# A change to a kernel

A Trainium2 kernel in raw Bass. Each change is traced through the code before it is run; then its result is given, and at the end why.

## The inputs

From the reference program:

~~~python
kernel_name = 'mk_flamingo_gated_d2_seqx_r4_414dc5'
~~~

The reference program's inputs, by name, type and shape:

~~~text
x: float32 [8, 112, 256]
ctx_768: float32 [8, 375, 192]
g_xattn: float32 [2]
g_ffn: float32 [2]
L0_xattn_Wq: float32 [256, 256]
L0_xattn_bq: float32 [256]
L0_xattn_Wk: float32 [192, 256]
L0_xattn_bk: float32 [256]
L0_xattn_Wv: float32 [192, 256]
L0_xattn_bv: float32 [256]
L0_xattn_Wo: float32 [256, 256]
L0_xattn_bo: float32 [256]
L0_ffn_ln_gamma: float32 [256]
L0_ffn_ln_beta: float32 [256]
L0_ffn_abel_w: float32 [256, 256]
L0_ffn_abel_b: float32 [256]
L0_ffn_moe_gate_w: float32 [256, 8]
L0_ffn_moe_gate_b: float32 [8]
L0_ffn_ew1: float32 [8, 256, 512]
L0_ffn_eb1: float32 [8, 512]
L0_ffn_ew2: float32 [8, 512, 256]
L0_ffn_eb2: float32 [8, 256]
L0_ffn_gens: float32 [3, 256, 256]
L0_ffn_gc_w: float32 [512, 1]
L0_ffn_gc_b: float32 [1]
L1_xattn_Wq: float32 [256, 1024]
L1_xattn_Wk: float32 [192, 1024]
L1_xattn_Wv: float32 [192, 1024]
L1_xattn_Wo: float32 [1024, 256]
L1_xattn_bo: float32 [256]
L1_xattn_q_down: float32 [256, 32]
L1_xattn_q_up: float32 [32, 1024]
L1_xattn_q_alpha: float32 [1]
L1_xattn_k_down: float32 [192, 32]
L1_xattn_k_up: float32 [32, 1024]
L1_xattn_k_alpha: float32 [1]
L1_xattn_v_down: float32 [192, 32]
L1_xattn_v_up: float32 [32, 1024]
L1_xattn_v_alpha: float32 [1]
L1_xattn_o_down: float32 [1024, 32]
L1_xattn_o_up: float32 [32, 256]
L1_xattn_o_alpha: float32 [1]
L1_xattn_Wk_ipa: float32 [192, 1024]
L1_xattn_Wv_ipa: float32 [192, 1024]
L1_ffn_Wg_s: float32 [512, 256]
L1_ffn_Wu_s: float32 [512, 256]
L1_ffn_Wd_s: float32 [256, 512]
L1_ffn_Wg: float32 [8, 512, 256]
L1_ffn_Wu: float32 [8, 512, 256]
L1_ffn_Wd: float32 [8, 256, 512]
L1_ffn_Wr: float32 [8, 256]
L1_ffn_rb: float32 [8]
~~~

## The kernel

This version passes the check below. Parts that the changes do not touch are left out, as marked.

~~~python
from contextlib import ExitStack
import concourse.bass as bass
from concourse import mybir
F32 = mybir.dt.float32
F16 = mybir.dt.float16
U32 = mybir.dt.uint32
ALU = mybir.AluOpType
ACT = mybir.ActivationFunctionType
AX = mybir.AxisListType
B, S, C = 8, 112, 256
KV, CKV = 375, 192
H = 16
K2 = CKV - 128
CHUNK = 125
NCH = KV // CHUNK
T = B * S
HT = T // 2
E = 8
FF = 512
NM = FF // 128
WS = 64.0
CLAMP = 10000.0
EPS = 1e-5
IPA = 4
ORG = KV - IPA
# ... lines 26 to 31 stand in the diff
_at = 0
for _n, _l in (("bq", C), ("bo0", C), ("abel_b", C), ("gate_b", E), ("bo1", C), ("rb", E)):
    ROW[_n] = (_at, _l)
    _at += _l
ROWS = _at
# ... lines 37 to 43 stand in the diff
DOWN_N, UP_N = C + 2 * 256 + 1024, 3 * 1024 + C
STAGES, CHUNK_N = 3, 2048
LN_SMALL = 7
class Layer:
    def __init__(self, index, dim):
        self.index, self.dim = index, dim
        self.width = H * dim
        self.tiles = self.width // 128
        self.qt = min(4, self.tiles)
        self.per_tile = 128 // dim
        self.vw = min(512, self.width)
        self.grouped = 512 // (2 * dim)
        self.groups = H // self.grouped
        self.keys = KV if index == 0 else ORG
# ... lines 58 to 60 left out
        self.v_units = [("v", c, w) for c in range(NCH) for w in range(self.width // self.vw)]
        self.i_units = [("i",)] if index else []
        self.front = self.q_units + self.k_units + self.i_units + self.v_units
        self.out = [("t", g) for g in range(nq)] + [("o",)]
        if index == 0:
            at = {0: 0, 1: 3, 2: 5, 3: 7, 4: 9, 5: 11}
            out_at = {0: 5, 1: 8}
# ... lines 68 to 73 stand in the diff
        for n, u in enumerate(self.out):
            self.steps[out_at[n]].append(("out", u))
    def units(self, kinds):
        n, found = 0, []
        for h in range(H):
# ... lines 79 to 85 left out
def build(nc, a, out):
    ctx = ExitStack()
    with ctx:
        def sb(name, shape, dt=F32):
            return ctx.enter_context(nc.sbuf_tensor(name, shape, dt))
        def sem(name):
            return ctx.enter_context(nc.semaphore(name))
        X = sb("X", [S, B, C])
# ... lines 94 to 99 left out
        W0 = sb("W0", [128, 2, PA0_N], F16)
        WKV0 = sb("WKV0", [128, 4, 2 * C], F16)
        RW = sb("RW", [1, 2, ROWS], F16)
        W1 = sb("W1", [128, 2, 8 * 1024], F16)
        qz = sb("qz", [128, 2, 2, H, S], F16)
        KT = sb("KT", [128, 12288], F16)
# ... lines 106 to 120 stand in the diff
        ones16 = sb("ones16", [1, 512], F16)
        os16 = sb("os16", [1, S], F16)
        zero16 = sb("zero16", [1, 128], F16)
        iota8 = sb("iota8", [S, E])
        nm = sb("nm", [S, 4])
        sums = sb("sums", [S, 2, H])
# ... lines 127 to 146 left out
        KI = sb("KI", [128, 2, 8, B * IPA], F16)
        zi = sb("zi", [S, 3, H, IPA])
        pn = sb("pn", [S, 2, H, IPA])
# ... lines 150 to 156 stand in the diff
        vi_dram = nc.dram_tensor("vi_scratch", [B * IPA, 2, 1024], F16).ap()
        kT = [[KT[:, (2 * p + q) * 3000:(2 * p + q + 1) * 3000].rearrange("p (t k) -> p t k", t=8)
               for q in range(2)] for p in range(2)]
        MW = KT[:, :].rearrange("p (u q n) -> p u q n", u=2, q=2)
        VF = V[:, :, :, :, :].rearrange("p a b c d -> p (a b c d)")
# ... lines 162 to 172 left out
            return W0[:, q, o + k * n:o + (k + 1) * n]
        def row(name, q):
            o, n = ROW[name]
# ... lines 176 to 182 stand in the diff
            ipa_mm ipa_hi ipa_lo ipa_stored ipa_ctx ffn ffn_rest mix halves0 halves1""".split()
        s = {n: sem(n) for n in names}
# ... lines 185 to 191 stand in the diff
                s[f"{n}_{L}"] = sem(f"{n}_{L}")
        for n in "e_mm e_hi e_lo e_f e_in".split():
            s[n] = sem(n)
        layers = [Layer(0, 16), Layer(1, 64)]
        LD = VF[0:3 * RANK, 0:DOWN_N + UP_N]
        LO, at = {}, 0
# ... lines 198 to 226 left out
        def context_cut(dst, j):
            hi = dst[:, 0, j * 2048:(j + 1) * 2048]
            return hi, [(slice(0, 128), 0, 1024, dst[:, 1, j * 2048:j * 2048 + 1024]),
                        (slice(K2, 128), 1024, 1024, hi[K2:128, 1024:2048])]
        for name, j, kk, cols, dn, up in [("q", 0, 256, 1024, "qd", "qu"), ("k", 1, 256, 1024, "kd", "ku"),
# ... lines 232 to 238 left out
            hi = W1[:, 0, j * 2048:(j + 1) * 2048]
            hi, lo = context_cut(W1, j) if name in "kv" else \
# ... lines 241 to 359 left out
        def psum_out(L, group, h):
            c = (h % L.grouped) * 2 * L.dim
            return OBK[group % 2][0:S, c:c + 2 * L.dim].rearrange("p (q d) -> p q d", q=2)
# ... lines 363 to 396 left out
        def front_done(L, bv, bs, which):
            F, U, _, _ = counts(L)
            last = {"q": len(L.q_units), "k": len(L.q_units) + len(L.k_units),
                    "i": len(L.q_units) + len(L.k_units) + len(L.i_units), "v": len(L.front)}[which]
            if isinstance(bs, int) and bs == 0:
                return last
            if bs == 1 and isinstance(bv, int):
                return F + last
            number = {("front", u) if kind == "front" else ("out", u): n
                      for _, kind, u, n in L.units(("front", "out"))}
            u = L.front[last - 1]
            inner = number[("front", u)] + 1
            return 2 * F + (bv - 2) * U + inner
# ... lines 410 to 418 left out
        def attention_tensor(pe, L):
# ... lines 420 to 427 left out
            def unit(kind, u, n, ns, bv, bs, behind=1):
                bank = GB[ns % 2]
                if ns >= 2:
                    pe.wait_ge(g_free, n - 1)
                if u[0] == "q":
                    for t in range(L.qt):
                        i = 0
                        for k in range(2):
                            for qa, qb in PARTS:
                                mm = pe.matmul(bank[:, t * S:(t + 1) * S], wq(qa, k, u[1] * 4 + t),
# ... lines 438 to 440 left out
                        if l == 0:
                            for q in range(2):
                                mm = pe.matmul(bank[:, t * S:(t + 1) * S], row("bq", q)[:, t * 128:(t + 1) * 128],
                                               ones16[:, 0:S], start=False, stop=(q == 1))
                elif u[0] == "k":
                    pairs = context_products(kv, kj, slice(u[1] * 128, (u[1] + 1) * 128),
                                             lambda q, k: cT[:, q, k, bass.ds(bv * KV, L.keys)])
                    for i, (w, c) in enumerate(pairs):
                        mm = pe.matmul(bank[:, 0:L.keys], w, c, start=(i == 0), stop=(i == 4))
                elif u[0] == "v":
                    m = min(CHUNK, L.keys - u[1] * CHUNK)
                    pairs = context_products(kv, kj + 1, slice(u[2] * L.vw, (u[2] + 1) * L.vw),
                                             lambda q, k: cT[:, q, k, bass.ds(bv * KV + u[1] * CHUNK, m)])
                    for i, (w, c) in enumerate(pairs):
                        mm = pe.matmul(bank[0:m, 0:L.vw], c, w, start=(i == 0), stop=(i == 4))
                elif u[0] == "i":
                    pe.wait_ge(g_free, front_done(L, bv, bs, "q"))
                    for h in range(H):
                        dst = bank[0:S, h * 2 * IPA:(h + 1) * 2 * IPA].rearrange("p (q j) -> p q j", q=2)
                        for qa in range(2):
                            mm = pe.matmul(dst, qz[:, bs % 2, qa, h, :], KI[:, :, h // 2, bass.ds(bv * IPA, IPA)],
                                           start=(qa == 0), stop=(qa == 1))
                elif u[0] == "t":
                    if u[1] == 0:
                        pe.wait_ge(s[f"o_rd{l}"], (bv + 1) * L.groups)
                    for j in range(L.qt):
                        c0 = (u[1] * 4 + j) * 128
                        mm = pe.transpose(bank[:, j * S:(j + 1) * S], OB[:, c0:c0 + 128], identf[0:S, 0:S])
                else:
                    pe.wait_ge(g_free, n - behind + 1)
                    i, last = 0, 3 * L.tiles - 1
                    for t in range(L.tiles):
                        for qa, qb in PARTS:
                            pe.matmul(bank[0:S, 0:C], OT[:, qa, t, :], wo(qb, t), start=(i == 0), stop=False)
                            i += 1
# ... lines 476 to 546 stand in the diff
        def q_cuts(L, u, bs):
            for side in range(2):
                r = slice(64 * side, 64 * side + 64)
                h0 = 8 * u[1] + side
                yield (r, lambda q, r=r, h0=h0: qz[r, bs % 2, q, h0:h0 + 7:2, :])
        def attention_scalar(act, L):
            l = L.index
            g_mm, g_hi = s[f"g_mm{l}"], s[f"g_hi{l}"]
            def unit(kind, u, n, ns, bv, bs):
                if not acts(u):
                    return
# ... lines 558 to 565 stand in the diff
                                           ACT.Copy, scale=QSCALE[1])
                        if side:
                            x.then_inc(g_hi, 1)
                elif u[0] == "k":
                    act.activation(kT[bs % 2][0][:, u[1], 0:L.keys], bank[:, 0:L.keys], ACT.Copy,
                                   scale=1.0 / WS).then_inc(g_hi, 1)
                elif u[0] == "v":
                    m = min(CHUNK, L.keys - u[1] * CHUNK)
                    act.activation(V[0:m, bs % 2, 0, u[1], u[2] * 512:u[2] * 512 + L.vw], bank[0:m, 0:L.vw],
                                   ACT.Copy, scale=1.0 / WS).then_inc(g_hi, 1)
                else:
                    g = u[1]
# ... lines 578 to 615 stand in the diff
                    ipa_exp(0, 0)
            batch("first", 0, 0)
            with act.Fori(0, (B - 2) // 2) as r:
                b = r * 2 + 1
# ... lines 620 to 627 stand in the diff
            l = L.index
            g_mm, g_hi, g_free = s[f"g_mm{l}"], s[f"g_hi{l}"], s[f"g_free{l}"]
            step = ALU.mult, ALU.subtract
            def unit(kind, u, n, ns, nh, bv, bs):
                bank = GB[ns % 2]
                if acts(u):
                    dve.wait_ge(g_hi, nh + 1)
# ... lines 635 to 643 stand in the diff
                                                     QSCALE[1], dst(0), *step)
                elif u[0] == "k":
                    x = dve.scalar_tensor_tensor(kT[bs % 2][1][:, u[1], 0:L.keys], bank[:, 0:L.keys], 1.0 / WS,
                                                 kT[bs % 2][0][:, u[1], 0:L.keys], *step)
                elif u[0] == "v":
                    m = min(CHUNK, L.keys - u[1] * CHUNK)
                    c = slice(u[2] * 512, u[2] * 512 + L.vw)
                    x = dve.scalar_tensor_tensor(V[0:m, bs % 2, 1, u[1], c], bank[0:m, 0:L.vw], 1.0 / WS,
                                                 V[0:m, bs % 2, 0, u[1], c], *step)
                elif u[0] == "t":
                    t = slice(u[1] * L.qt, (u[1] + 1) * L.qt)
                    x = dve.scalar_tensor_tensor(OT[:, 1, t, :],
                                                 bank[:, 0:L.qt * S].rearrange("p (t n) -> p t n", t=L.qt), 1.0,
                                                 OT[:, 0, t, :], *step)
                elif u[0] == "o":
                    xb = X[:, bass.ds(bv, 1), :]
                    x = dve.scalar_tensor_tensor(xb, bank[0:S, 0:C].rearrange("p (a n) -> p a n", a=1),
                                                 tgs[:, l:l + 1], xb, ALU.mult, ALU.add)
                else:
                    sc = zi[:, 2, :, :]
                    if bs >= 1:
                        dve.wait_ge(s["ipa_pn1"], bv)
                    dve.tensor_reduce(sc, bank[0:S, 0:H * 2 * IPA].rearrange("p (h q j) -> p h j q", h=H, q=2),
                                      AX.X, ALU.add).then_inc(s["ipa_sc1"], 1)
                    dve.wait_ge(s["ipa_sc1"], bv + 1)
                    dve.tensor_reduce(si[:, 0, :], sc, AX.X, ALU.max).then_inc(s["ipa_m1"], 1)
                    dve.wait_ge(s["ipa_m1"], bv + 1)
                    dve.tensor_tensor(zi[:, 0, :, :], sc, bc(si[:, 0, :].unsqueeze(2), [S, H, IPA]),
                                      ALU.subtract).then_inc(s["ipa_z1"], 1)
                    dve.wait_ge(s["ipa_z1"], bv + 1)
                    x = dve.tensor_copy(si[:, 0, 0:1], si[:, 0, 1:2])
                x.then_inc(g_free, 1)
            def ipa_rest(bv, bs):
                dve.wait_ge(s["ipa_e1"], bv + 1)
                dve.tensor_reduce(si[:, 1, :], zi[:, 1, :, :], AX.X, ALU.add).then_inc(s["ipa_s1"], 1)
                dve.wait_ge(s["ipa_s1"], bv + 1)
# ... lines 680 to 712 stand in the diff
                halves = OBK[gs % 2][0:S, :].rearrange("p (h q d) -> p h q d", h=L.grouped, q=2)
                ob = OB[:, g * 256:(g + 1) * 256].rearrange("p (h d) -> p h d", h=L.grouped)
                dve.tensor_copy(ob, halves[:, :, 0, :]).then_inc(s[f"halves{l}"], 1)
                dve.wait_ge(s[f"halves{l}"], 2 * group + 1)
                dve.tensor_tensor(ob, ob, halves[:, :, 1, :], ALU.add).then_inc(s[f"halves{l}"], 1)
                dve.wait_ge(s[f"halves{l}"], 2 * group + 2)
                dve.wait_ge(s[f"r_done{l}"], group + 1)
                dve.scalar_tensor_tensor(ob, ob, OS if l else 1.0,
                                         bc(rinv[:, heads].unsqueeze(2), [S, L.grouped, L.dim]),
# ... lines 722 to 743 stand in the diff
                    ipa_rest(0, 0)
            batch("first", 0, 0)
            with dve.Fori(0, (B - 2) // 2) as r:
                b = r * 2 + 1
# ... lines 748 to 783 stand in the diff
                b = r * 2 + 1
                patches(b, 1)
                patches(b + 1, 2)
            patches(B - 1, B - 1)
# ... lines 788 to 800 stand in the diff
                pairs = context_products(WI1, 0, slice(t * 128, (t + 1) * 128), lambda q, k: ci_sb[:, q, k, :])
                for i, (w, c) in enumerate(pairs):
                    mm = pe.matmul(GB[0][:, t * B * IPA:(t + 1) * B * IPA], w, c, start=(i == 0), stop=(i == 4))
            mm.then_inc(s["ipa_mm"], 1)
            for w in range(2):
                if w:
                    pe.wait_ge(s["ipa_lo"], 1)
                pairs = context_products(WI1, 1, slice(w * 512, (w + 1) * 512), lambda q, k: ci_sb[:, q, k, :])
                for i, (weight, c) in enumerate(pairs):
                    mm = pe.matmul(GB[1 - w][0:B * IPA, :], c, weight, start=(i == 0), stop=(i == 4))
                mm.then_inc(s["ipa_mm"], 1)
        def ipa_scalar(act):
            act.wait_ge(s["ipa_mm"], 1)
            act.activation(KI[:, 0, :, :].rearrange("p t n -> p (t n)"), GB[0][:, 0:8 * B * IPA], ACT.Copy,
                           scale=1.0 / WS).then_inc(s["ipa_hi"], 1)
# ... lines 816 to 829 left out
        def router_tensor(pe, l, turned):
            name, bias = ("gate", "gate_b") if l == 0 else ("router1", "rb")
            pe.wait_ge(s["ln_tlo"], turned)
            for b in range(B):
# ... lines 834 to 839 left out
                for q in range(2):
                    mm = pe.matmul(dst, ones16[:, 0:S], row(bias, q), start=False, stop=(q == 1))
            mm.then_inc(s[f"rt_mm_{l}"], 1)
        def router_scalar(act, l):
# ... lines 844 to 846 left out
            else:
                act.wait_ge(s["rt_mm_1"], 1)
                act.activation(lg[:, :, :], pb[4][0:S, 0:B * E].rearrange("p (b e) -> p b e", b=B), ACT.Sigmoid,
                               scale=1.0 / WS).then_inc(s["rt_lg_1"], 1)
# ... lines 851 to 897 left out
            def turn(ev, es, first, last):
                for kind, d, half in expert_order(es, first, last):
                    work(kind, ev + d, es + d, half)
# ... lines 901 to 913 left out
        SUM = [pb[4:6], pb[6:8]]
# ... lines 915 to 1135 left out
        EU = []
# ... lines 1137 to 1141 left out
        KEPT = [n for n, (kind, g, t) in enumerate(EU) if kind == "square" or (kind == "horner" and t == 1)]
        F0 = len(chunks0)
        W1ST, W1END = F0 + LORA_CHUNKS, F0 + LORA_CHUNKS + 4
        order = [("cut", n, j) for n in range(F0, W1ST) for j in range(len(lo_pieces(n)))]
# ... lines 1146 to 1281 left out
        def mix_vector(dve):
# ... lines 1283 to 1297 left out
            dve.tensor_tensor(zz[:, 0, :], zz[:, 0, :], zz[:, 2, :], ALU.add).then_inc(s["mix"], 1)
# ... lines 1299 to 1301 left out
            for b in range(B):
                dve.scalar_tensor_tensor(X[:, b, :], Z[:, b, :], zz[:, 2, b:b + 1], X[:, b, :], ALU.mult,
                                         ALU.add).then_inc(s["ffn"], 1)
# ... lines 1305 to 1314 left out
        def _(sp):
            sp.dma_start(X[:, :, :], a["x"].rearrange("b s c -> s b c")).then_inc(s["x_in"], 16)
            sp.dma_start(tg[:, :], a["gates"].partition_broadcast(S)).then_inc(s["small_in"], 16)
            sp.dma_start(lora_s[:, :], a["alphas"].partition_broadcast(128)).then_inc(s["small_in"], 16)
            sp.dma_start(gam[:, :, :], a["vecs"].partition_broadcast(S)).then_inc(s["small_in"], 16)
            sp.dma_start(b1[:, :, :], a["eb1"]).then_inc(s["small_in"], 16)
            sp.dma_start(gc_b[:, :], a["gc_b"].partition_broadcast(S)).then_inc(s["small_in"], 16)
            chunks_sync(sp, 0, NC0)
            sp.wait_ge(s["g_free0"], G_ALL[0])
            experts_sync(sp, 0, E)
            sp.wait_ge(s["m_lo_0"], 2 * E)
            for j in range(2):
                sp.dma_start(ST[:, j, 0:3 * 512], a["gens"][j, :, :]).then_inc(s["e_in"], 16)
            sp.wait_ge(s["e_f"], 3)
            sp.wait_ge(s["e_lo"], 1)
            sp.wait_ge(s["chunk_lo"], NC0)
            chunks_sync(sp, NC0, NC1)
            sp.wait_ge(s["ipa_lo"], 3)
            for q, part in enumerate((vi_sb, vi_sb2)):
                sp.dma_start(vi_dram[:, q, :], part).then_inc(s["ipa_stored"], 16)
            sp.wait_ge(s["ipa_stored"], 32)
            attention_sync(sp, layers[1])
            sp.wait_ge(s["g_free1"], G_ALL[1])
            experts_sync(sp, 1, E + 1)
            sp.wait_ge(s["ffn"], FFN0 + 4)
            sp.dma_start(out.rearrange("b s c -> s b c"), X[:, :, :]).then_inc(s["x_in"], 16)
            sp.wait_ge(s["x_in"], 32)
        @block.gpsimd
        def _(pool):
            pool.memset(cT[K2:128, 1, 1, :], 1.0).then_inc(s["below_set"], 1)
            pool.wait_ge(s["below_set"], 1)
            pool.memset(identf[:, :], 0.0).then_inc(s["ident_set"], 1)
            pool.wait_ge(s["ident_set"], 1)
            pool.affine_select(out=identf[:, :], in_=identf[:, :], compare_op=ALU.not_equal, fill=1.0, base=0,
                               pattern=[[-1, 128]], channel_multiplier=1).then_inc(s["ident_set"], 1)
            pool.memset(mask[:, :], 1.0).then_inc(s["ident_set"], 1)
            pool.wait_ge(s["ident_set"], 3)
            pool.affine_select(out=mask[:, :], in_=mask[:, :], compare_op=ALU.is_ge, fill=0.0, base=0,
                               pattern=[[-16, 8]], channel_multiplier=1).then_inc(s["ident_set"], 1)
            pool.wait_ge(s["ident_set"], 4)
            pool.affine_select(out=mask[:, :], in_=mask[:, :], compare_op=ALU.is_ge, fill=0.0, base=15,
                               pattern=[[16, 8]], channel_multiplier=-1).then_inc(s["ident_set"], 1)
# ... lines 1357 to 1363 stand in the diff
            pool.wait_ge(s["below_set"], 2)
            experts_gpsimd(pool, 0, E)
            pool.wait_ge(s["ffn"], FFN0)
            pool.memset(qflat, 0.0).then_inc(s["const_set"], 1)
            attention_gpsimd(pool, layers[1])
            experts_gpsimd(pool, 1, E + 1)
        @block.scalar
        def _(act):
            norm_scalar(act, 0)
            act.wait_ge(s["small_in"], 16 * 5)
# ... lines 1374 to 1379 stand in the diff
            experts_scalar(act, 0, E, "first")
            turn_scalar(act, 1)
            router_scalar(act, 0)
# ... lines 1383 to 1391 left out
            act.wait_ge(s["const_set"], 1)
# ... lines 1393 to 1397 left out
            experts_scalar(act, 1, E + 1, "rest")
        @block.vector
        def _(dve):
# ... lines 1401 to 1406 stand in the diff
            turn_vector(dve, 0)
            dve.wait_ge(s["tanh_done"], 1)
            dve.tensor_scalar(tgs[:, 0:1], tg[:, 0:1], 1.0 / WS, None, ALU.mult).then_inc(s["lora_scale"], 1)
# ... lines 1410 to 1414 left out
            dve.wait_ge(s["g_free0"], G_ALL[0])
# ... lines 1416 to 1419 left out
            dve.wait_ge(s["ident_set"], 6)
# ... lines 1421 to 1431 left out
            dve.wait_ge(s["below_set"], 2)
# ... lines 1433 to 1438 left out
            dve.wait_ge(s["const_set"], 1)
# ... lines 1440 to 1450 left out
        def _(pe):
            pe.wait_ge(s["ident_set"], 2)
# ... lines 1453 to 1539 left out
~~~

## The check

Each version is built for the chip and then run in the instruction-level simulator with its race detector on. The run must end, and the outputs must be finite and agree with the reference within bounds. A version can fail by a data race, a semaphore race, a deadlock, NaN or inf, wrong values, a read of memory that it has not written, or a refusal by the build. The simulator fills memory that was never written with NaN and refuses most reads of bytes that still belong to an earlier tile.

## Change 1, to the kernel above

~~~diff
--- before.py
+++ after.py
@@ -26,6 +26,7 @@
 RANK = 32
 HS = 16.0
 OS = 16.0
+NP = H // 2
 SQ, DEG = 2, 8
 PARTS = ((0, 0), (0, 1), (1, 0))
 ROW = {}
@@ -37,7 +38,7 @@
 PA0 = {"Wq": (0, C), "Wo": (2 * C, C), "abel": (4 * C, C), "gate": (6 * C, E), "router1": (6 * C + 2 * E, E)}
 PA0_N = 6 * C + 4 * E
 STAGE_N = 3072
-NORM_LAG = (3, 3)
+NORM_LAG = 2
 FIRST_BETWEEN = 6
 SPLIT_AT = 4
 HB = 4
@@ -68,6 +69,9 @@
         else:
             at = {n: min(15, n) for n in range(len(self.front))}
             out_at = {0: 4, 1: 5, 2: 11}
+        order = [0, 2, 4, 6, 1, 3, 5, 7]
+        self.order = list(range(H)) if index else order + [8 + h for h in order]
+        self.pairs = [self.order[2 * p:2 * p + 2] for p in range(NP)]
         self.steps = [[] for _ in range(H)]
         for n, u in enumerate(self.front):
             self.steps[at[n]].append(("front", u))
@@ -106,15 +110,16 @@
         V = sb("V", [128, 2, 2, NCH, 1024], F16)
         WI1 = KT[:, 0:8192].rearrange("p (q n) -> p q n", q=2)
         flat = ST[:, :, :].rearrange("p a n -> p (a n)")
-        P_ = flat[0:S, 0:2 * KV].rearrange("p (a n) -> p a n", a=2)
-        SC = flat[0:S, 768:768 + 2 * KV].rearrange("p (a n) -> p a n", a=2)
-        OB = flat[0:S, 1536:1536 + 1024]
-        PT = flat[0:CHUNK, 2560:2560 + 2 * NCH * S].bitcast(F16)\
-            .rearrange("p (a q c n) -> p a q c n", a=2, q=2, c=NCH)
-        OT = flat[:, 3328:3328 + 8 * S].bitcast(F16).rearrange("p (q t n) -> p q t n", q=2, t=8)
-        qu = flat[:, 4352:4352 + 4 * S].bitcast(F16).rearrange("p (a q t n) -> p a q t n", a=2, q=2, t=2)
-        mask = sb("mask", [128, 8], F16)
+        P_ = flat[0:S, 0:4 * KV].rearrange("p (a j n) -> p a j n", a=2, j=2)
+        OB = flat[0:S, 1504:1504 + 1024]
+        PT = flat[0:CHUNK, 2528:2528 + 4 * NCH * S].bitcast(F16)\
+            .rearrange("p (a j q n) -> p a j q n", a=2, j=2, q=2)
+        OT = flat[:, 3872:3872 + 8 * S].bitcast(F16).rearrange("p (t q n) -> p q t n", q=2, t=8)
+        SC = flat[0:S, 4100:4100 + 4 * KV].rearrange("p (a j n) -> p a j n", a=2, j=2)
+        mask = sb("mask", [128, 8])
+        par = sb("par", [128, 2])
         qflat = qz[:, :, :, :, :].rearrange("p a q h n -> p (a q h n)")
+        qv = qflat[:, 0:16 * S].rearrange("p (a v q t n) -> p a v q t n", a=2, v=2, q=2, t=2)
         hf = qflat[:, 0:8 * HT].bitcast(F32).rearrange("p (a n) -> p a n", a=HB)
         sg = qflat[:, 8 * HT:16 * HT].bitcast(F32).rearrange("p (a n) -> p a n", a=HB)
         identf = sb("identf", [128, 128])
@@ -150,7 +155,10 @@
         si = sb("si", [S, 3, H])
         eb2 = sb("eb2", [E, 2, C], F16)
         zz = sb("zz", [S, 3, B])
-        pb = [ctx.enter_context(nc.psum_tensor(f"pb{i}", [128, 512], F32)) for i in range(8)]
+        SP2 = ctx.enter_context(nc.psum_tensor("sp", [128, 2, 512], F32))
+        TP2 = ctx.enter_context(nc.psum_tensor("tp", [128, 2, 512], F32))
+        pb = [SP2[:, 0, :], SP2[:, 1, :], TP2[:, 0, :], TP2[:, 1, :]] + \
+             [ctx.enter_context(nc.psum_tensor(f"pb{i}", [128, 512], F32))[:, :] for i in range(4, 8)]
         SB_, TB_, OBK, GB = pb[0:2], pb[2:4], pb[4:6], pb[6:8]
         wdB = ZA[:, :, :].rearrange("p b c -> p (b c)")[:, 0:2 * T].rearrange("p (a n) -> p a n", a=2)
         wd_dram = [nc.dram_tensor(f"wd_scratch{l}", [E, 2, HT], F32).ap() for l in range(2)]
@@ -176,7 +184,7 @@
             return RW[0:1, q, o:o + n]
         def bc(ap, shape):
             return ap.broadcast_to(shape)
-        names = """x_in small_in ident_set const_set ones_set below_set eyes_set
+        names = """x_in small_in ident_set par_set const_set ones_set below_set eyes_set
             tanh_done lora_scale
             chunk_lora_mm chunk_added chunk_hi chunk_lo
             ln_stats ln_aggr ln_small ln_sqrt ln_norm ln_tmm ln_thi ln_tlo
@@ -185,7 +193,7 @@
         s["chunk_in"] = [sem(f"chunk_in{i}") for i in range(STAGES)]
         for L in range(2):
             for n in """s_mm clip_done mx_done exp_done t_mm hi_done lo_done pv_mm g_mm g_hi g_free
-                    qz_done o_rd r_done x_up ipa_patch ipa_sc ipa_z ipa_m ipa_e ipa_s ipa_r ipa_pn vi_in""".split():
+                    o_rd r_done x_up ipa_patch ipa_sc ipa_z ipa_m ipa_e ipa_s ipa_r ipa_pn vi_in""".split():
                 s[f"{n}{L}"] = sem(f"{n}{L}")
             for n in """m_in0 m_in1 m_hi m_lo u_mm u_act u_wt u_hf u_hi u_lo d_mm wd_mm wd_act wd_lo wd_out
                     w_in0 w_in1 moved rt_mm rt_lg rt_m8 rt_i8 rt_sm rt_wd rt_act f_mm f_act f_dve""".split():
@@ -476,71 +484,83 @@
                     for q in range(2):
                         mm = pe.matmul(bank[0:S, 0:C], (os16 if l else ones16)[:, 0:S], row(f"bo{l}", q), start=False, stop=(q == 1))
                 mm.then_inc(g_mm, 1)
-            def scores(bv, bs, h):
-                i, st = bv * H + h, bs * H + h
-                if h == 0:
+            def scores(bv, bs, p):
+                i, st = bv * NP + p, bs * NP + p
+                if p == 0:
                     pe.wait_ge(g_free, front_done(L, bv, bs, "k"))
-                    if l == 0:
-                        pe.wait_ge(s["qz_done0"], 4 * bv + 4)
-                if st >= 2:
-                    pe.wait_ge(s["mx_done0"] if l == 0 else s["exp_done1"], i - 1)
+                if st >= 1:
+                    pe.wait_ge(s["mx_done0"] if l == 0 else s["exp_done1"], 2 * i)
                 for n, (qa, qb) in enumerate(PARTS):
-                    mm = pe.matmul(SB_[st % 2][0:S, 0:L.keys], qz[:, bs % 2, qa, h, :],
-                                   kT[bs % 2][qb][:, h // L.per_tile, 0:L.keys], start=(n == 0), stop=(n == 2))
+                    for j, h in enumerate(L.pairs[p]):
+                        if l == 0:
+                            t, r = h // 8, slice(32 * (h % 8 // 2), 32 * (h % 8 // 2) + 32)
+                            q = qv[r, bs % 2, h % 2, qa, t, :]
+                        else:
+                            t, r = h // 2, slice(64 * (h % 2), 64 * (h % 2) + 64)
+                            q = qz[r, bs % 2, qa, h, :]
+                        mm = pe.matmul(SB_[j][0:S, 0:L.keys], q, kT[bs % 2][qb][r, t, 0:L.keys],
+                                       start=(n == 0), stop=(n == 2))
                 mm.then_inc(s[f"s_mm{l}"], 1)
             def turn(i, st):
-                pe.wait_ge(s["exp_done0"] if l == 0 else s["ipa_patch1"], i + 1)
-                if st >= 2:
-                    pe.wait_ge(s[f"lo_done{l}"], i - 1)
-                for c in range(NCH):
-                    mm = pe.transpose(TB_[st % 2][0:CHUNK, c * S:(c + 1) * S],
-                                      P_[:, st % 2, c * CHUNK:(c + 1) * CHUNK], identf[0:S, 0:S])
+                if l == 0:
+                    pe.wait_ge(s["exp_done0"], 2 * i + 2)
+                else:
+                    pe.wait_ge(s["ipa_patch1"], i + 1)
+                if st >= 1:
+                    pe.wait_ge(s[f"lo_done{l}"], i)
+                for j in range(2):
+                    for c in range(NCH):
+                        mm = pe.transpose(TB_[j][0:CHUNK, c * S:(c + 1) * S],
+                                          P_[:, st % 2, j, c * CHUNK:(c + 1) * CHUNK], identf[0:S, 0:S])
                 mm.then_inc(s[f"t_mm{l}"], 1)
-            def weigh(bv, bs, h):
-                i, st = bv * H + h, bs * H + h
-                if h == 0:
+            def weigh(bv, bs, p):
+                i, st = bv * NP + p, bs * NP + p
+                if p == 0:
                     pe.wait_ge(g_free, front_done(L, bv, bs, "v"))
                     if l == 1:
                         pe.wait_ge(s[f"vi_in{bs % 2}"], (bv - bs % 2) * 16 + 32)
-                group, gs = bv * L.groups + h // L.grouped, bs * L.groups + h // L.grouped
-                if h % L.grouped == 0 and gs >= 2:
+                group, gs = bv * L.groups + 2 * p // L.grouped, bs * L.groups + 2 * p // L.grouped
+                if 2 * p % L.grouped == 0 and gs >= 2:
                     pe.wait_ge(s[f"o_rd{l}"], group - 1)
                 pe.wait_ge(s[f"lo_done{l}"], i + 1)
-                for c in range(NCH):
-                    for qa in range(2):
-                        mm = pe.matmul(psum_out(L, gs, h), PT[:, st % 2, qa, c, :],
-                                       V[0:CHUNK, bs % 2, :, c, h * L.dim:(h + 1) * L.dim],
-                                       start=(c == 0 and qa == 0), stop=(c == NCH - 1 and qa == 1))
+                for j, h in enumerate(L.pairs[p]):
+                    for c in range(NCH):
+                        for qa in range(2):
+                            mm = pe.matmul(psum_out(L, gs, h), PT[:, st % 2, j, qa, c * S:(c + 1) * S],
+                                           V[0:CHUNK, bs % 2, :, c, h * L.dim:(h + 1) * L.dim],
+                                           start=(c == 0 and qa == 0), stop=(c == NCH - 1 and qa == 1))
                 mm.then_inc(s[f"pv_mm{l}"], 1)
             def batch(where, bv, bs):
                 todo = unit_numbers(L, where, bv, bs)
                 at = {u: ns for _, kind, u, n, ns, _ in todo if kind == "out"}
                 behind = at[L.out[-1]] - at[L.out[-2]] if at else 1
-                for h in range(H):
-                    scores(bv, bs, h)
-                    if bs or h >= 3:
-                        if h >= 3:
-                            weigh(bv, bs, h - 3)
-                        else:
-                            weigh(bv - 1, bs - 1, H + h - 3)
-                    if bs or h >= 2:
-                        turn(bv * H + h - 2, bs * H + h - 2)
+                for p in range(NP):
+                    if bs or p >= 1:
+                        turn(bv * NP + p - 1, bs * NP + p - 1)
+                    if p >= 2:
+                        weigh(bv, bs, p - 2)
+                    elif bs:
+                        weigh(bv - 1, bs - 1, NP + p - 2)
                     for hh, kind, u, n, ns, _ in todo:
-                        if hh == h:
+                        if hh // 2 == p:
                             d = 1 if kind == "front" else -1
                             unit(kind, u, n, ns, bv + d, bs + d, behind)
+                    if p < NP - 1:
+                        scores(bv, bs, p + 1)
+                    elif where != "last":
+                        scores(bv + 1, bs + 1, 0)
             for _, kind, u, n, ns, _ in prologue_units(L):
                 unit(kind, u, n, ns, 0, 0)
+            scores(0, 0, 0)
             batch("first", 0, 0)
             with pe.Fori(0, (B - 2) // 2) as r:
                 b = r * 2 + 1
                 batch("middle", b, 1)
                 batch("middle", b + 1, 2)
             batch("last", B - 1, B - 1)
-            for i in range(B * H - 2, B * H):
-                turn(i, i)
-                weigh(B - 1, B - 1, i - 1 - (B - 1) * H)
-            weigh(B - 1, B - 1, H - 1)
+            turn(B * NP - 1, B * NP - 1)
+            weigh(B - 1, B - 1, NP - 2)
+            weigh(B - 1, B - 1, NP - 1)
             for _, kind, u, n, ns, _ in tail_units(L):
                 unit(kind, u, n, ns, B - 1, B - 1)
         QSCALE = {0: -0.25 / WS, 1: 0.125 / WS}
@@ -558,8 +578,10 @@
                 bank = GB[ns % 2]
                 act.wait_ge(g_mm, n + 1)
                 if u[0] == "q" and l == 0:
-                    act.activation(qu[:, bs % 2, 0, :, :], bank[:, 0:2 * S].rearrange("p (t n) -> p t n", t=2),
-                                   ACT.Copy, scale=QSCALE[0]).then_inc(g_hi, 1)
+                    for v in range(2):
+                        x = act.activation(qv[:, bs % 2, v, 0, :, :], bank[:, 0:2 * S].rearrange("p (t n) -> p t n", t=2),
+                                           ACT.Copy, scale=par[:, v:v + 1])
+                    x.then_inc(g_hi, 1)
                 elif u[0] == "q":
                     for side, (r, dst) in enumerate(q_cuts(L, u, bs)):
                         x = act.activation(dst(0), bank[r, 0:4 * S].rearrange("p (t n) -> p t n", t=4),
@@ -578,38 +600,41 @@
                     act.activation(OT[:, 0, g * L.qt:(g + 1) * L.qt, :],
                                    bank[:, 0:L.qt * S].rearrange("p (t n) -> p t n", t=L.qt), ACT.Copy)\
                        .then_inc(g_hi, 1)
-            def exps(bv, bs, h):
-                i, st = bv * H + h, bs * H + h
-                act.wait_ge(s["mx_done1"] if l else s["clip_done0"], i + 1)
-                if st >= 2:
+            def exps(bv, bs, p, j):
+                i, st, h = bv * NP + p, bs * NP + p, L.pairs[p][j]
+                if j == 0:
+                    act.wait_ge(s["mx_done1"] if l else s["clip_done0"], i + 1)
+                if st >= 2 and j == 0:
                     act.wait_ge(s[f"t_mm{l}"], i - 1)
-                if h == 0 and bs >= 2:
+                if p == 0 and j == 0 and bs >= 2:
                     act.wait_ge(s[f"o_rd{l}"], (bv - 1) * L.groups)
-                src = SC[:, st % 2, :] if l == 0 else SB_[st % 2][0:S, 0:L.keys]
-                act.activation(P_[:, st % 2, 0:L.keys], src, ACT.Exp, bias=nm[:, st % 4:st % 4 + 1],
+                src = SC[:, st % 2, j, :] if l == 0 else SB_[j][0:S, 0:L.keys]
+                c = 2 * (st % 2) + j
+                act.activation(P_[:, st % 2, j, 0:L.keys], src, ACT.Exp, bias=nm[:, c:c + 1],
                                scale=1.0 if l else -1.0,
                                accum_out=sums[:, bs % 2, h:h + 1]).then_inc(s[f"exp_done{l}"], 1)
             def hi(i, st):
                 act.wait_ge(s[f"t_mm{l}"], i + 1)
                 if st >= 2:
                     act.wait_ge(s[f"pv_mm{l}"], i - 1)
-                act.activation(PT[:, st % 2, 0, :, :], TB_[st % 2][0:CHUNK, 0:NCH * S]
-                               .rearrange("p (c n) -> p c n", c=NCH), ACT.Copy).then_inc(s[f"hi_done{l}"], 1)
+                act.activation(PT[:, st % 2, :, 0, :], TP2[0:CHUNK, :, 0:NCH * S], ACT.Copy)\
+                   .then_inc(s[f"hi_done{l}"], 1)
             def ipa_exp(bv, bs):
                 act.wait_ge(s["ipa_z1"], bv + 1)
                 act.activation(zi[:, 1, :, :], zi[:, 0, :, :], ACT.Exp).then_inc(s["ipa_e1"], 1)
             def batch(where, bv, bs):
                 todo = unit_numbers(L, where, bv, bs)
-                for h in range(H):
-                    if bs or h >= 2:
-                        hi(bv * H + h - 2, bs * H + h - 2)
-                    exps(bv, bs, h)
-                    for hh, kind, u, n, ns, nh in todo:
-                        if hh == h:
-                            d = 1 if kind == "front" else -1
-                            unit(kind, u, n, ns, bv + d, bs + d)
-                            if u[0] == "i":
-                                ipa_exp(bv + d, bs + d)
+                for p in range(NP):
+                    if bs or p >= 1:
+                        hi(bv * NP + p - 1, bs * NP + p - 1)
+                    for j in range(2):
+                        exps(bv, bs, p, j)
+                        for hh, kind, u, n, ns, nh in todo:
+                            if hh == 2 * p + j:
+                                d = 1 if kind == "front" else -1
+                                unit(kind, u, n, ns, bv + d, bs + d)
+                                if u[0] == "i":
+                                    ipa_exp(bv + d, bs + d)
             for _, kind, u, n, ns, nh in prologue_units(L):
                 unit(kind, u, n, ns, 0, 0)
                 if u[0] == "i":
@@ -620,8 +645,7 @@
                 batch("middle", b, 1)
                 batch("middle", b + 1, 2)
             batch("last", B - 1, B - 1)
-            for i in range(B * H - 2, B * H):
-                hi(i, i)
+            hi(B * NP - 1, B * NP - 1)
             for _, kind, u, n, ns, nh in tail_units(L):
                 unit(kind, u, n, ns, B - 1, B - 1)
         def attention_vector(dve, L):
@@ -635,9 +659,10 @@
                 else:
                     dve.wait_ge(g_mm, n + 1)
                 if u[0] == "q" and l == 0:
-                    x = dve.scalar_tensor_tensor(qu[:, bs % 2, 1, :, :],
-                                                 bank[:, 0:2 * S].rearrange("p (t n) -> p t n", t=2), QSCALE[0],
-                                                 qu[:, bs % 2, 0, :, :], *step)
+                    for v in range(2):
+                        x = dve.scalar_tensor_tensor(qv[:, bs % 2, v, 1, :, :],
+                                                     bank[:, 0:2 * S].rearrange("p (t n) -> p t n", t=2),
+                                                     par[:, v:v + 1], qv[:, bs % 2, v, 0, :, :], *step)
                 elif u[0] == "q":
                     for r, dst in q_cuts(L, u, bs):
                         x = dve.scalar_tensor_tensor(dst(1), bank[r, 0:4 * S].rearrange("p (t n) -> p t n", t=4),
@@ -680,33 +705,33 @@
                 dve.reciprocal(si[:, 2, :], si[:, 1, :]).then_inc(s["ipa_r1"], 1)
                 dve.wait_ge(s["ipa_r1"], bv + 1)
                 if bs >= 2:
-                    dve.wait_ge(s["ipa_patch1"], (bv - 1) * H)
+                    dve.wait_ge(s["ipa_patch1"], (bv - 1) * NP)
                 dve.tensor_tensor(pn[:, bs % 2, :, :], zi[:, 1, :, :], bc(si[:, 2, :].unsqueeze(2), [S, H, IPA]),
                                   ALU.mult).then_inc(s["ipa_pn1"], 1)
-            def maxima(bv, bs, h):
-                i, st = bv * H + h, bs * H + h
+            def maxima(bv, bs, p):
+                i, st = bv * NP + p, bs * NP + p
                 dve.wait_ge(s[f"s_mm{l}"], i + 1)
-                src = SB_[st % 2][0:S, 0:L.keys]
+                c = 2 * (st % 2)
                 if l == 0:
                     if st >= 2:
-                        dve.wait_ge(s["exp_done0"], i - 1)
-                    dve.tensor_scalar(SC[:, st % 2, :], src, -CLAMP, CLAMP, ALU.max, ALU.min,
-                                      accum_out=nm[:, st % 4:st % 4 + 1]).then_inc(s["mx_done0"], 1)
-                    dve.wait_ge(s["mx_done0"], i + 1)
-                    dve.tensor_scalar(SC[:, st % 2, :], SC[:, st % 2, :], CLAMP, None, ALU.min)\
+                        dve.wait_ge(s["exp_done0"], 2 * i - 2)
+                    for j in range(2):
+                        dve.tensor_scalar(SC[:, st % 2, j, :], SB_[j][0:S, 0:L.keys], -CLAMP, CLAMP, ALU.max, ALU.min,
+                                          accum_out=nm[:, c + j:c + j + 1]).then_inc(s["mx_done0"], 1)
+                    dve.wait_ge(s["mx_done0"], 2 * i + 2)
+                    dve.tensor_scalar(SC[:, st % 2, :, :], SC[:, st % 2, :, :], CLAMP, None, ALU.min)\
                        .then_inc(s["clip_done0"], 1)
                     return
-                dve.tensor_reduce(nm[:, st % 4:st % 4 + 1], src, AX.X, ALU.max, negate=True)\
+                dve.tensor_reduce(nm[:, c:c + 2], SP2[0:S, :, 0:L.keys], AX.X, ALU.max, negate=True)\
                    .then_inc(s[f"mx_done{l}"], 1)
             def lo(i, st):
                 dve.wait_ge(s[f"hi_done{l}"], i + 1)
-                dve.scalar_tensor_tensor(PT[:, st % 2, 1, :, :], TB_[st % 2][0:CHUNK, 0:NCH * S]
-                                         .rearrange("p (c n) -> p c n", c=NCH), 1.0, PT[:, st % 2, 0, :, :],
-                                         *step).then_inc(s[f"lo_done{l}"], 1)
+                dve.scalar_tensor_tensor(PT[:, st % 2, :, 1, :], TP2[0:CHUNK, :, 0:NCH * S], 1.0,
+                                         PT[:, st % 2, :, 0, :], *step).then_inc(s[f"lo_done{l}"], 1)
             def normalise(bv, bs, g):
                 group, gs = bv * L.groups + g, bs * L.groups + g
                 heads = slice(g * L.grouped, (g + 1) * L.grouped)
-                dve.wait_ge(s[f"pv_mm{l}"], bv * H + (g + 1) * L.grouped)
+                dve.wait_ge(s[f"pv_mm{l}"], bv * NP + (g + 1) * L.grouped // 2)
                 if gs >= 1:
                     dve.wait_ge(s[f"o_rd{l}"], group)
                 dve.reciprocal(rinv[:, heads], sums[:, bs % 2, heads]).then_inc(s[f"r_done{l}"], 1)
@@ -722,22 +747,23 @@
                                          ALU.mult, ALU.mult).then_inc(s[f"o_rd{l}"], 1)
             def batch(where, bv, bs):
                 todo = unit_numbers(L, where, bv, bs)
-                for h in range(H):
-                    maxima(bv, bs, h)
-                    if bs or h >= 2:
-                        lo(bv * H + h - 2, bs * H + h - 2)
-                    for g in range(L.groups):
-                        at = (g + 1) * L.grouped + NORM_LAG[l]
-                        if at == h:
-                            normalise(bv, bs, g)
-                        elif at == h + H and bs:
-                            normalise(bv - 1, bs - 1, g)
-                    for hh, kind, u, n, ns, nh in todo:
-                        if hh == h:
-                            d = 1 if kind == "front" else -1
-                            unit(kind, u, n, ns, nh, bv + d, bs + d)
-                            if u[0] == "i":
-                                ipa_rest(bv + d, bs + d)
+                for p in range(NP):
+                    maxima(bv, bs, p)
+                    if bs or p >= 1:
+                        lo(bv * NP + p - 1, bs * NP + p - 1)
+                    for j in range(2):
+                        for hh, kind, u, n, ns, nh in todo:
+                            if hh == 2 * p + j:
+                                d = 1 if kind == "front" else -1
+                                unit(kind, u, n, ns, nh, bv + d, bs + d)
+                                if u[0] == "i":
+                                    ipa_rest(bv + d, bs + d)
+                        for g in range(L.groups) if j == 0 else ():
+                            at = (g + 1) * L.grouped // 2 - 1 + NORM_LAG
+                            if at == p:
+                                normalise(bv, bs, g)
+                            elif at == p + NP and bs:
+                                normalise(bv - 1, bs - 1, g)
             for _, kind, u, n, ns, nh in prologue_units(L):
                 unit(kind, u, n, ns, nh, 0, 0)
                 if u[0] == "i":
@@ -748,36 +774,19 @@
                 batch("middle", b, 1)
                 batch("middle", b + 1, 2)
             batch("last", B - 1, B - 1)
-            for i in range(B * H - 2, B * H):
-                lo(i, i)
+            lo(B * NP - 1, B * NP - 1)
             normalise(B - 1, B - 1, L.groups - 1)
             for _, kind, u, n, ns, nh in tail_units(L):
                 unit(kind, u, n, ns, nh, B - 1, B - 1)
         def attention_gpsimd(pool, L):
             l = L.index
-            if l == 0:
-                def masks(bv, bs):
-                    pool.wait_ge(s["g_free0"], front_done(L, bv, bs, "q"))
-                    for q in range(2):
-                        for t in range(2):
-                            pool.tensor_tensor(qz[:, bs % 2, q, 8 * t:8 * t + 8, :],
-                                               bc(qu[:, bs % 2, q, t, :].unsqueeze(1), [128, 8, S]),
-                                               bc(mask[:, :].unsqueeze(2), [128, 8, S]), ALU.mult)\
-                                .then_inc(s["qz_done0"], 1)
-                masks(0, 0)
-                masks(1, 1)
-                with pool.Fori(1, B // 2) as r:
-                    b = r * 2
-                    masks(b, 2)
-                    masks(b + 1, 3)
-                return
             def patches(bv, bs):
                 pool.wait_ge(s["ipa_pn1"], bv + 1)
-                for h in range(H):
-                    i, st = bv * H + h, bs * H + h
-                    pool.wait_ge(s["exp_done1"], i + 1)
-                    pool.tensor_tensor(P_[:, st % 2, ORG:KV], pn[:, bs % 2, h, :],
-                                       bc(sums[:, bs % 2, h:h + 1], [S, IPA]), ALU.mult)\
+                for p in range(NP):
+                    i, st = bv * NP + p, bs * NP + p
+                    pool.wait_ge(s["exp_done1"], 2 * i + 2)
+                    pool.tensor_tensor(P_[:, st % 2, :, ORG:KV], pn[:, bs % 2, 2 * p:2 * p + 2, :],
+                                       bc(sums[:, bs % 2, 2 * p:2 * p + 2].unsqueeze(2), [S, 2, IPA]), ALU.mult)\
                         .then_inc(s["ipa_patch1"], 1)
             patches(0, 0)
             with pool.Fori(0, (B - 2) // 2) as r:
@@ -788,13 +797,13 @@
         def attention_sync(sp, L):
             for b in range(B):
                 if b >= 2:
-                    sp.wait_ge(s["pv_mm1"], (b - 1) * H)
+                    sp.wait_ge(s["pv_mm1"], (b - 1) * NP)
                 for q in range(2):
                     sp.dma_start(V[CHUNK - IPA:CHUNK, b % 2, q, NCH - 1, :],
                                  vi_dram[b * IPA:(b + 1) * IPA, q, :]).then_inc(s[f"vi_in{b % 2}"], 16)
         cI = [[cT[:, q, k, :].rearrange("p (b n) -> p b n", b=B)[:, :, ORG:KV] for k in range(2)] for q in range(2)]
-        vi_sb = flat[0:B * IPA, 4352:4864].bitcast(F16)
-        vi_sb2 = flat[0:B * IPA, 4864:5376].bitcast(F16)
+        vi_sb = flat[0:B * IPA, 4800:5312].bitcast(F16)
+        vi_sb2 = flat[0:B * IPA, 5312:5824].bitcast(F16)
         ci_sb = KT[:, 8192:8192 + 4 * B * IPA].rearrange("p (q k n) -> p q k n", q=2, k=2)
         def ipa_tensor(pe):
             for t in range(8):
@@ -1357,7 +1366,6 @@
             pool.iota(iota8[:, :], [[1, E]], base=0, channel_multiplier=0, allow_small_or_imprecise_dtypes=True)\
                 .then_inc(s["ident_set"], 1)
             pool.wait_ge(s["ident_set"], 5)
-            attention_gpsimd(pool, layers[0])
             affine(pool, SPLIT_AT, B, s["ffn_rest"])
             pool.wait_ge(s["g_free0"], G_ALL[0])
             pool.memset(cT[K2:128, 1, 1, :], 0.0).then_inc(s["below_set"], 1)
@@ -1374,6 +1382,7 @@
             act.activation(tg[:, :], tg[:, :], ACT.Tanh).then_inc(s["tanh_done"], 1)
             chunks_scalar(act, 0, NC0)
             turn_scalar(act, 0)
+            act.wait_ge(s["par_set"], 2)
             attention_scalar(act, layers[0])
             norm_scalar(act, 1)
             norm_scalar(act, 2)
@@ -1401,6 +1410,11 @@
             dve.memset(ones16[:, :], 1.0).then_inc(s["ones_set"], 1)
             dve.memset(zero16[:, :], 0.0).then_inc(s["ones_set"], 1)
             dve.memset(os16[:, :], OS).then_inc(s["ones_set"], 1)
+            dve.wait_ge(s["ident_set"], 5)
+            dve.tensor_reduce(par[:, :], mask[:, :].rearrange("p (j v) -> p v j", v=2), AX.X, ALU.add)\
+               .then_inc(s["par_set"], 1)
+            dve.wait_ge(s["par_set"], 1)
+            dve.tensor_scalar(par[:, :], par[:, :], QSCALE[0], None, ALU.mult).then_inc(s["par_set"], 1)
             dve.wait_ge(s["x_in"], 16)
             norm_vector(dve, 0, X, Y)
             chunks_vector(dve, 0, NC0)
~~~

### Trace

1. Hunks in order.
 - `NP = 8`; `NORM_LAG` becomes 2, counted in pairs.
 - `self.order` and `self.pairs`: layer 0 gets (0,2),(4,6),(1,3),(5,7),(8,10)…; layer 1 gets (2p, 2p+1).
 - ST views: P_, OB, PT, OT and SC are re-laid, `qu` goes, `mask` becomes F32, and `par` and `qv` are new.
 - PSUM: `SP2` and `TP2` are two-bank tensors; pb[0..3] are their halves.
 - Semaphores: `par_set` added, `qz_done` removed.
 - PE, ACT, DVE and Pool loops run by pair. Pool masking for layer 0 goes.
 - `vi_sb` moves to 4800 and `vi_sb2` to 5312. DVE builds `par`; ACT waits for `par_set` 2.

2. Layout in f32 columns. P_ is 0..1500 and OB 1504..2528. PT is 2528 + 4·3·112 = 3872. OT is 3872..4768, and SC is 4100..5600. Do OT and SC collide? OT is now `(t q n)`; layer 0 has two tiles, so it uses 2·2·112 F16 = 224 columns, up to 4096. SC is used only for l == 0 and starts at 4100. Layer 1 uses all of OT, to 4768, below `vi_sb` at 4800. The end, 5824, lies inside ST, which holds at least two 3072-column parts. The overlap does not occur.

3. `par`. Mask column j is 1 where p//16 == j, and `(j v) -> p v j` summed gives 1 where (p//16)%2 == v, then times QSCALE. Mask is complete at ident_set 5 (memset 1, select 2, memset 3, selects 4 and 5, iota 6). Could iota supply the fifth count? The Trainium skill describes the GpSimd queue as strict FIFO; iota is queued behind the last select, so its count follows. The two DVE instructions are separated by `wait_ge(par_set, 1)`. ACT waits for 2. DVE's own later read of `par` follows g_hi, which ACT posts after that wait. Pool has no prior wait on DVE, so no cycle forms.

4. Layer 0 scores. Head 5 gives t=0, r = 64..96, v=1: those rows hold heads 4 and 5, and v=1 zeroes head 4. Head 10 gives t=1, r=32..64, v=0. The values are right. Do two row tiles share a bank? Pair (0,2) uses rows 0 and 32 into SB_[0] and SB_[1]; (4,6) uses rows 64 and 96. The skill forbids different row tiles in one bank at once; j selects separate banks, and the next pair waits `mx_done0 >= 2*i`, both reads of the preceding pair. Each bank has its own start and stop. The start rows 0/32/64/96 are legal.

5. Removed Pool masks and their waits. qv halves are written by ACT then DVE on all 128 partitions; scores p == 0 waits g_free through the k units, which follow q. Reuse: the q unit for batch bv+1 is issued on PE after all scores of bv-1, so g_mm orders the overwrite of its parity. Layer 1 qz needs zeros only for the `i` unit, which the qflat memset still supplies. `hf` and `sg` use starts after g_free0 reaches G_ALL.

6. `affine(pool, SPLIT_AT, B, …)` now runs without masks before it. Its body is left out. Masks ended on a g_free0 count in mid attention (batch 7's q unit, made during batch 6), which could not have ordered the norms after attention. The printed lines show no wait lost that it could have rested on.

7. Score reuse and nm. Pair i waits for 2i counts: i=1 needs 2, i=8 needs 16, i=63 needs 126. Layer 0 posts two mx_done per pair, layer 1 two exp_done. SC and nm slots alternate: maxima(i) waits exp_done0 ≥ 2i-2, pairs through i-2. In layer 1, scores(i) already waited for all earlier exps. The reduce of `SP2[0:S,:,0:371]` gives [S,2] into nm[c:c+2], and one DVE read over two banks is permitted.

8. P_, PT, TB. exps(i) waits t_mm ≥ i-1, freeing pair i-2's P_ slot. turn waits exp_done0 ≥ 2i+2 or ipa_patch1 ≥ i+1; the patch waits exp_done1 ≥ 2i+2 and fills columns 371..374 of both heads. turn(i) waits lo_done ≥ i, so both TP banks are free. hi waits pv_mm ≥ i-1. lo follows hi_done. Columns c*S match 336.

9. Deadlock? PE step p: turn(p-1), weigh(p-2), units, scores(p+1). Layer 1's p=2 has four units (front 4, t0, front 5, t1). The third needs the first freed: DVE must do maxima(2), whose scores were issued at step 1, and lo(1), whose hi(1) needs turn(1), already issued at the head of step 2. ACT's exps(2,0) needs only maxima(2). It closes. Normalise g at p = 2g+3 needs weigh(2g+1), issued that step before units; group 3 and layer 0 fall at p=1 of the next batch, before t at p=2. The last batch ends with turn(63), weigh(6), weigh(7), and DVE does lo(63) then the last normalise.

10. Does OB get overwritten early? Layer 1 writes group 0 at DVE p=3; t0 and t1 were drained by DVE at p=2. sums[1] at b=3, bs=1 has no o_rd wait; exps(0) waits maxima of batch 3, queued on DVE behind batch 1's normalise, so it is ordered.

11. Early scores of the next batch. The call passes bs+1, so (b+2, 3): slot 1, equal to the next trip's bs=1. `front_done` with bv=1, bs=1 takes F+last; later ones take the running formula. All layer 1 units are at step ≤ 15, issued before this call. V at p≥3 (layer 0) or p≥5 is overwritten after weigh(7) of the old batch at p=1. The DMA wait (b-1)*NP covers batches through b-2.

12. Operands. `scale=par[:, v:v+1]` is a [128,1] pointer scale, which the Trainium skill allows on ACTIVATE. Growth is about 24 bytes a partition, and PSUM still totals eight banks.

13. Forecast: no fault was found. The riskiest access is the unmasked qv read by row tiles, closed by g_free through `front_done(..., "k")` and separate banks. Residual doubt is the hidden affine body and two-bank PSUM handling in left-out lines.

Verdict before the run: it passes the check (chance of passing: 82 in 100).

### Result

The version passed the check. It also gave the right result on a Trainium2 chip.

## Why change 1 passed

A near version was refused by the build:

~~~text
AssertionError: tensor_tensor on nc.gpsimd: min with in0 dt.float32, in1 dt.float32 and out dt.float32 has no Pool-engine datapath: with a floating-point out the Pool engine runs only pow, or add, subtract and mult on floating-point inputs (neuron-cc: NCC_IBIR766 "the Pool engine only supports pow/add/subtract/mult for float TensorTensor", or NCC_IXCG966 / NCC_IXCG083 when in0 is a 32- or 64-bit integer); use nc.vector.tensor_tensor
  line 1366, in build: @block.gpsimd
  line 1386, in _: attention_gpsimd(pool, layers[0])
  line 791, in attention_gpsimd: clips(0, 0)
  line 789, in clips: pool.tensor_tensor(SC[:, st % 2, j, :], SC[:, st % 2, j, :], bc(limit[:, :], [S, KV]), ALU.min)\
~~~

From that version to this one (the hunks that bear on the fault; 4 others are left out):

~~~diff
--- before.py
+++ after.py
@@ -722,4 +719,7 @@
                         dve.tensor_scalar(SC[:, st % 2, j, :], SB_[j][0:S, 0:L.keys], -CLAMP, CLAMP, ALU.max, ALU.min,
                                           accum_out=nm[:, c + j:c + j + 1]).then_inc(s["mx_done0"], 1)
+                    dve.wait_ge(s["mx_done0"], 2 * i + 2)
+                    dve.tensor_scalar(SC[:, st % 2, :, :], SC[:, st % 2, :, :], CLAMP, None, ALU.min)\
+                       .then_inc(s["clip_done0"], 1)
                     return
                 dve.tensor_reduce(nm[:, c:c + 2], SP2[0:S, :, 0:L.keys], AX.X, ALU.max, negate=True)\
@@ -781,19 +781,4 @@
         def attention_gpsimd(pool, L):
             l = L.index
-            if l == 0:
-                def clips(bv, bs):
-                    for p in range(NP):
-                        for j in range(2):
-                            i, st = bv * NP + p, bs * NP + p
-                            pool.wait_ge(s["mx_done0"], 2 * i + j + 1)
-                            pool.tensor_tensor(SC[:, st % 2, j, :], SC[:, st % 2, j, :], bc(limit[:, :], [S, KV]), ALU.min)\
-                                .then_inc(s["clip_done0"], 1)
-                clips(0, 0)
-                with pool.Fori(0, (B - 2) // 2) as r:
-                    b = r * 2 + 1
-                    clips(b, 1)
-                    clips(b + 1, 2)
-                clips(B - 1, B - 1)
-                return
             def patches(bv, bs):
                 pool.wait_ge(s["ipa_pn1"], bv + 1)
@@ -1384,5 +1367,4 @@
                 .then_inc(s["ident_set"], 1)
             pool.wait_ge(s["ident_set"], 5)
-            attention_gpsimd(pool, layers[0])
             affine(pool, SPLIT_AT, B, s["ffn_rest"])
             pool.wait_ge(s["g_free0"], G_ALL[0])
~~~

The lines that decide the case keep the layer 0 upper clip on VectorE: `dve.tensor_scalar(SC[:, st % 2, :, :], SC[:, st % 2, :, :], CLAMP, None, ALU.min)`. The near version put that minimum on Pool, as `pool.tensor_tensor(... bc(limit[:, :], [S, KV]), ALU.min)`, reached through `clips(0, 0)`. The message refuses it: with a floating-point output the Pool engine runs only pow, or add, subtract and mult on floating-point inputs. The rule comes from the message; the skill pages only advise VectorE for max and min. The Pool multiply that stays, in `patches`, falls in the permitted set.

The clip's counts also hold. The pair posts two `mx_done0`; DVE waits for `2 * i + 2`, clips both halves and posts one `clip_done0`. `exps` waits for `i + 1` at j == 0, which covers j == 1 on the same queue. The slot is rewritten only after `exp_done0` reaches `2 * i - 2`, that is, pairs through i-2.

The other exposed place, row tiles without Pool masks, holds through separate banks `SB_[j]`, the `mx_done0` wait of `2 * i` before reuse, and `par` zeroing the other head of the 32 rows.

The trace in hindsight. The forecast was right. One detail of step 9 is wrong: `exps(2,0)` does not need only maxima(2), since at `st >= 2` it also waits for `t_mm` of `i - 1`; that count comes from turn(0), issued a step earlier, so the argument still closes. Steps 4, 5 and 7 did most of the work: row tiles and banks, the removed masks, and score reuse (2, 16 and 126 counts for pairs 1, 8 and 63). The trace did not examine the clip: step 7 counts `mx_done` and the SC slots, but neither the clip's engine nor the `clip_done0` wait of `i + 1` is tested, and step 12 checks only the `par` scale and space. That is the place where the near version failed. Step 6 rested on the left-out body of `affine`, and step 5 on left-out uses of `hf` and `sg`. The pass in the check, and the right result on the chip, settle both doubts and the two-bank PSUM reads for the runs made.

To carry over. When elementwise work is moved between VectorE and Pool, check the exact operation and dtypes against what Pool can run: by the message a floating-point `min` in `tensor_tensor` is refused there, while `mult` is allowed. Then recount the semaphore that the moved instruction posts against each wait on it.
